# A change to a kernel

A Trainium2 kernel in raw Bass. Each change is traced through the code before it is run; then its result is given, and at the end why.

## The inputs

From the reference program:

~~~python
kernel_name = 'mk_adaln_ffn_d2_seqx_r8_b8cb38'
~~~

The reference program's inputs, by name, type and shape:

~~~text
x: float32 [8, 128, 512]
itok_B_3_7: int32 [8]
itok_B_2_6: int32 [8]
L0_cond_weight: float32 [8, 512, 512]
L0_ffn_gate_q: int32 [1792, 512]
L0_ffn_gate_absmax: float32 [14336]
L0_ffn_up_q: int32 [1792, 512]
L0_ffn_up_absmax: float32 [14336]
L0_ffn_down_q: int32 [512, 1792]
L0_ffn_down_absmax: float32 [14336]
L1_cond_W_gate: float32 [1376, 512]
L1_cond_W_up: float32 [1376, 512]
L1_cond_W_down: float32 [512, 1376]
L1_cond_A_gate: float32 [1, 16, 16, 512]
L1_cond_B_gate: float32 [1, 16, 1376, 16]
L1_cond_A_up: float32 [1, 16, 16, 512]
L1_cond_B_up: float32 [1, 16, 1376, 16]
L1_cond_A_down: float32 [1, 16, 16, 1376]
L1_cond_B_down: float32 [1, 16, 512, 16]
L1_ffn_w_gate: float32 [256, 512]
L1_ffn_s_wgate: float32 [256]
L1_ffn_w_up: float32 [256, 512]
L1_ffn_s_wup: float32 [256]
L1_ffn_w_down: float32 [512, 256]
L1_ffn_s_wdown: float32 [512]
L1_ffn_inv_gate: float32 [512]
L1_ffn_inv_up: float32 [512]
L1_ffn_inv_inter: float32 [256]
~~~

## The kernel

This version passes the check below. Parts that the changes do not touch are left out, as marked.

~~~python
from contextlib import ExitStack
import concourse.bass as bass
from concourse import mybir
ALU = mybir.AluOpType
ACT = mybir.ActivationFunctionType
AX_X = mybir.AxisListType.X
F32 = mybir.dt.float32
F32R = mybir.dt.float32r
BF16 = mybir.dt.bfloat16
I32 = mybir.dt.int32
I8 = mybir.dt.int8
P = 128
B, S, H = 8, 128, 512
T = B * S
HK = H // P
HALF = T // 2
# ... lines 17 to 21 left out
I1 = 256
IK = I1 // P
RANK = 16
R2 = 2 * RANK
LSTACK = 3 * R2
GU = HK * 2 * P
DM = MT // 2
DN = DM * P
NG = MT
ND = 2 * HK
HI, LO = 0, 1
QMAX = 127.0
# ... lines 34 to 41 left out
def build(nc, x_t, ids0, ids1, cond_w, nf_gu_q, nf_gu_s, nf_dn_q, nf_dn_s, w1_gu, w1_gu_last, w1_dn,
          lora_a, lora_b, lora_ad, lora_bd, wq_gu, wq_dn, rows, ident, rank_mask, batch_mask, out):
    n_exp0, n_exp1 = cond_w.shape[0], lora_a.shape[0]
    lora_sel = nc.dram_tensor("lora_sel", (R2, FT, B, P), F32, kind="Internal").ap()
    x1_tok = nc.dram_tensor("x1_tok", (B, P, H), F32, kind="Internal").ap()
    with ExitStack() as ctx:
# ... lines 48 to 55 left out
        def sem(name):
            return ctx.enter_context(nc.semaphore(name))
# ... lines 58 to 64 left out
        x_f = at("x_f", r_wide, [P, 4, HK, S], F32)
        cond_f = at("cond_f", r_wide + 2048 * 4, [P, 4, HK, H], F32)
        h_split = at("h_split", r_wide, [P, MT, 2, T], F32R)
        y_split = at("y_split", r_mid, [P, 2, HK, T], F32R)
        x1_split = at("x1_split", r_mid, [P, 2, HK, T], F32R)
        w_split = at("w_split", r_ring, [P, 2, 2, GU], F32R)
        stage = at("stage", r_stage, [P, 2, 2 * GU], F32)
        chunk_q = at("chunk_q", r_stage, [P, RING, GU], I32)
        chunk_f = at("chunk_f", r_stage, [P, RING, GU], F32)
# ... lines 74 to 84 left out
        wd_early = at("wd_early", o_tail + 4096 * 4, [P, 2, 2, H], F32R)
        wd_late = at("wd_late", r_mid, [P, 8, 2, H], F32R)
        wd_last = at("wd_last", o_tail, [P, 2, H], F32R)
        a_raw = at("a_raw", r_mid + 7 * T * 4, [P, B, HK * R2], F32)
        t_sel = at("t_sel", r_lut, [P, 2, T], F32)
        x1_cp = at("x1_cp", r_lut + 2048 * 4, [P, 4, H], F32)
        ad_split = at("ad_split", r_lut + 9 * I1 * 4, [P, 2, FT, B * RANK], F32R)
        ad_raw = at("ad_raw", o_tail + 4096 * 4, [P, B, FT * RANK], F32)
        td_blocks = at("td_blocks", o_tail + 1024 * 4, [P, T], F32)
        wqd_split = at("wqd_split", o_tail + 2048 * 4, [P, 2, IK, H], F32R)
        wqg_split = at("wqg_split", r_ring, [P, 2, HK, 2 * I1], F32R)
        consts = at("consts", r_lut, [P, 9 * I1], F32)
        q_t = at("q_t", r_lut + 2560 * 4, [P, 2, HK, P], F32R)
        qi_t = at("qi_t", r_lut + 4608 * 4, [P, IK, P], F32R)
        x2b = at("x2b", r_xs, [P, H], BF16)
        xsm = at("xsm", r_xs + 256 * 4, [P, 2, H], F32)
        q_b = at("q_b", r_xs + 1280 * 4, [P, 2, H], BF16)
        bd_all = at("bd_all", r_idx, [P, H], F32)
        gu_f = at("gu_f", r_stage + 1024 * 4, [P, 2, I1], F32)
        it_f = at("it_f", r_stage + 1536 * 4, [P, I1], F32)
        it_b = at("it_b", r_stage + 1792 * 4, [P, I1], BF16)
        qi_b = at("qi_b", r_stage + 1920 * 4, [P, I1], BF16)
        x1_res = at("x1_res", r_stage + 2048 * 4, [P, 2, H], F32)
        res = at("res", r_stage + 3072 * 4, [P, 2, H], F32)
# ... lines 109 to 111 left out
        quant = at("quant", region(64), [P, 2, 3], F32)
        quant_i = at("quant_i", region(32), [P, 2, 3], F32)
        batch_of = at("batch_of", region(32), [P, B], F32)
        keep = at("keep", region(32), [P, 2, 2], F32)
        ids_sb = at("ids_sb", region(64), [1, 2 * B], I32)
        ps = ctx.enter_context(nc.psum_tensor("ps", [P, 8, 512], F32))
        ps_b = [ps[:, i, :].bitcast(BF16) for i in range(8)]
        inv_gu = consts[:, 0:2 * H]
        inv_it = consts[:, 1024:1024 + I1]
        s_gu = consts[:, 1280:1280 + 2 * I1]
        s_dn = consts[:, 1792:1792 + H]
        ids_in = sem("ids_in")
        ident_in = sem("ident_in")
        mask_in = sem("mask_in")
        x_in = [sem(f"x_in{i}") for i in range(2)]
        cond_in = [sem(f"cond_in{i}") for i in range(4)]
        nf_in = [sem(f"nf_in{i}") for i in range(RING)]
        ident_done = sem("ident_done")
        pe_y, yhi, ylo = sem("pe_y"), sem("yhi"), sem("ylo")
        r_ready, lines, luts = sem("r_ready"), sem("lines"), sem("luts")
        scaled, split = sem("scaled"), sem("split")
        x1_back_f = sem("x1_back_f")
        pe_gu, pe_dn = sem("pe_gu"), sem("pe_dn")
        silu, hmul, hhi, hsplit = sem("silu"), sem("hmul"), sem("hhi"), sem("hsplit")
        x1add, x1split = sem("x1add"), sem("x1split")
        sel_done = [sem(f"sel_done{i}") for i in range(B)]
        a_in = sem("a_in")
        a_wide_done = sem("a_wide_done")
        pe_t, t_scaled, t_hi, t_lo = sem("pe_t"), sem("t_scaled"), sem("t_hi"), sem("t_lo")
        pe_x1, x1_out = sem("pe_x1"), sem("x1_out")
        x1_stored = [sem(f"x1_stored{i}") for i in range(4)]
        w1_in = [sem(f"w1_in{i}") for i in range(2)]
        w1hi, w1lo, bhi, blo = sem("w1hi"), sem("w1lo"), sem("bhi"), sem("blo")
        pe_f = sem("pe_f")
        fsilu, fmul, fhi, flo = sem("fsilu"), sem("fmul"), sem("fhi"), sem("flo")
        wd_in = [sem(f"wd_in{i}") for i in range(3)]
        wdhi, wdlo = sem("wdhi"), sem("wdlo")
        wq_in = [sem(f"wq_in{i}") for i in range(2)]
        wqhi, wqlo = sem("wqhi"), sem("wqlo")
        rows_in = sem("rows_in")
# ... lines 152 to 158 stand in the diff
        isteps, fsteps, res_done = sem("isteps"), sem("fsteps"), sem("res_done")
        stored = [sem(f"stored{i}") for i in range(2)]
        def wd(f, hl):
            if f < 2:
                return wd_early[:, f, hl, :]
            return wd_late[:, f - 2, hl, :] if f < FT - 1 else wd_last[0:FLAST, hl, :]
        def frows(f):
# ... lines 166 to 172 stand in the diff
        def _(sp):
            def nf_load(q_src, s_src, u, w):
                sp.dma_start(chunk_q[:, u, 0:w], q_src).then_inc(nf_in[u], 16)
                for half in range(2):
                    sp.dma_start(chunk_f[64 * half:64 * half + 64, u, 512:512 + w],
                                 s_src[half:half + 1, :].to_broadcast([64, w])).then_inc(nf_in[u], 16)
            def one(i):
                return bass.ds(i, 1)
            def gu_load(j, c, u):
                w = GU // 2
                cols = slice(c * w, (c + 1) * w)
                if isinstance(j, int):
                    nf_load(nf_gu_q[j, :, cols], nf_gu_s[j, :, cols], u, w)
                else:
                    nf_load(nf_gu_q[one(j), :, cols].rearrange("a p n -> (a p) n"),
                            nf_gu_s[one(j), :, cols].rearrange("a p n -> (a p) n"), u, w)
# ... lines 189 to 197 stand in the diff
                if b == 0:
                    sp.wait_ge(ids_in, 32)
# ... lines 200 to 207 stand in the diff
            for c in range(2):
                sp.wait_ge(scaled, 2 * (c + 1))
                gu_load(2, c, c)
            for c in range(2):
                sp.wait_ge(scaled, 2 * (c + 3))
                gu_load(3, c, 2 + c)
            for b in range(B):
                e = sp.value_load(ids_sb[0:1, B + b:B + b + 1], min_val=0, max_val=n_exp1 - 1)
                sp.dma_start(lora_sel[:, :, b, :], lora_b[one(e)].rearrange("a r (t f) -> (a r) t f", f=P)).then_inc(sel_done[b], 16)
                sp.dma_start(bd_all[RANK * b:RANK * (b + 1), :],
                             lora_bd[one(e)].rearrange("a p n -> (a p) n")).then_inc(bd_in, 16)
            with sp.Fori(2, NG // 2) as i:
                for u in range(RING):
                    sp.wait_ge(scaled, 2 * (RING * i + u - RING + 1))
                    gu_load(2 * i + u // 2, u % 2, u)
            for d in range(ND):
                for c in range(2):
                    g = 2 * (NG + d) + c
                    sp.wait_ge(scaled, 2 * (g - RING + 1))
                    cols = chunk(DN, c)
                    nf_load(nf_dn_q[d, :, cols], nf_dn_s[d, :, cols], g % RING, DN // 2)
# ... lines 229 to 235 left out
                if d == 4:
                    sp.wait_ge(pe_gu, 2 * NG)
# ... lines 238 to 240 left out
            def w1_load(j, slot, w_src, width):
                sp.dma_start(stage[:, slot, 0:HK * 2 * width], w_src).then_inc(w1_in[slot], 16)
                for g in range(3):
                    if width == P:
                        src = lora_sel[:, one(j)] if not isinstance(j, int) else lora_sel[:, j:j + 1]
                        sp.dma_start(stage[R2 * g:R2 * g + R2, slot, GU:2 * GU],
                                     src.rearrange("r a b f -> r (a b f)")).then_inc(w1_in[slot], 16)
                    else:
                        sp.dma_start(stage[R2 * g:R2 * g + R2, slot, GU:GU + B * width].rearrange("r (b f) -> r b f", b=B),
                                     lora_sel[:, FT - 1, :, 0:width]).then_inc(w1_in[slot], 16)
# ... lines 251 to 263 left out
            with sp.Fori(1, (FT - 1) // 2) as i:
# ... lines 265 to 283 left out
            sp.dma_start(consts[:, :], rows.to_broadcast([P, 9 * I1])).then_inc(rows_in, 16)
            sp.wait_ge(wdlo, 4)
            sp.dma_start(stage[:, 1, 0:2 * H].rearrange("p (t n) -> p t n", t=2),
                         w1_dn[8 * P:10 * P, :].rearrange("(t p) n -> p t n", p=P)).then_inc(wd_in[2], 16)
            sp.dma_start(stage[0:FLAST, 1, 2 * H:3 * H], w1_dn[10 * P:, :]).then_inc(wd_in[2], 16)
# ... lines 289 to 291 left out
            sp.dma_start(stage[:, 1, 0:IK * H], wq_dn).then_inc(wq_in[1], 16)
# ... lines 293 to 306 left out
        def _(pool):
            def nf_split(j, slot, n, c):
# ... lines 309 to 312 left out
                scale = chunk_f[:, u, 512:512 + w]
                cols = chunk(n, c)
                pool.wait_ge(luts, LUTS * (g + 1))
                pool.tensor_tensor(whole, code, scale, ALU.mult).then_inc(scaled, 1)
                if c == 0 and (not isinstance(j, int) or j >= 2):
                    if isinstance(j, int) and j >= NG + 2:
                        pool.wait_ge(pe_dn, j - NG - 1)
                    else:
                        pool.wait_ge(pe_gu, 2 * (j - 1))
                pool.tensor_tensor(w_split[:, slot, HI, cols], code, scale, ALU.mult).then_inc(scaled, 1)
                pool.wait_ge(scaled, 2 * (g + 1))
                pool.tensor_tensor(w_split[:, slot, LO, cols], whole, w_split[:, slot, HI, cols].bitcast(F32),
                                   ALU.subtract).then_inc(split, 1)
            def h_lo(j, slot, t):
                n = 2 * j + t
                cols = slice(t * HALF, (t + 1) * HALF)
                hj = h_split[:, j, :, :] if isinstance(j, int) else h_split[:, bass.ds(j, 1), :, :].rearrange("p a h n -> p (a h) n")
                pool.wait_ge(hhi, n + 1)
                pool.tensor_tensor(hj[:, LO, cols], xs[:, slot, cols], hj[:, HI, cols].bitcast(F32),
                                   ALU.subtract).then_inc(hsplit, 1)
            def x1_split_tile(o):
                for t in range(2):
                    cols = slice(t * HALF, (t + 1) * HALF)
                    n = 2 * o + t
                    x1 = xs[:, o % 2, cols] if o < HK - 1 else x1_f[:, o, cols]
                    hi, lo = x1_split[:, HI, o, cols], x1_split[:, LO, o, cols]
                    pool.wait_ge(x1add, n + 1)
                    pool.tensor_scalar(hi, x1, 1.0, 0.0, ALU.mult, ALU.add).then_inc(x1split, 1)
# ... lines 341 to 344 left out
            for j in range(2):
                nf_split(j, j, GU, 0)
                nf_split(j, j, GU, 1)
            with pool.Fori(1, NG // 2) as i:
                for par in range(2):
                    j = 2 * i + par
                    nf_split(j, par, GU, 0)
                    h_lo(j - 2, par, 0)
                    nf_split(j, par, GU, 1)
# ... lines 354 to 367 left out
        def _(act):
            def nf_lines(j, slot, n, c):
                g = 2 * j + c
                first = isinstance(j, int) and g < 1
                w = n // 2
                r = chunk_f[:, 2 * slot + c, 0:w]
                act.wait_ge(r_ready, g + 1)
                def line(dst, coef, free):
                    if free is not None and not first:
                        act.wait_ge(luts, LUTS * (g - 1) + free)
                    act.activation(dst, r, ACT.Copy, scale=coef[0], bias=coef[1]).then_inc(lines, 1)
                if not isinstance(j, int) or g >= 2:
                    act.wait_ge(split, g - 1)
                line(lut_p[:, c, 0:w], P_LINES[0], None)
                line(line_p[:, 0, 0:w], P_LINES[1], 1)
                line(lut_n[:, c, 0:w], N_LINES[0], None)
                line(line_p[:, 1, 0:w], P_LINES[2], 3)
                line(line_n[:, 0, 0:w], N_LINES[1], 4)
                line(line_p[:, 2, 0:w], P_LINES[3], 5)
                line(line_n[:, 1, 0:w], N_LINES[2], 6)
            def h_silu(j, par):
                for t in range(2):
                    n = 2 * j + t
                    act.wait_ge(pe_gu, n + 1)
                    if t == 0 and (not isinstance(j, int) or j >= 2):
                        act.wait_ge(hsplit, 2 * (j - 1))
                    act.activation(xs[:, par, t * HALF:(t + 1) * HALF], ps[:, 4 * par + 2 * t, :],
                                   ACT.Silu).then_inc(silu, 1)
            def copy(dst, src):
                return act.activation(dst, src, ACT.Copy)
            def h_hi(j, par):
                hj = h_split[:, j, :, :] if isinstance(j, int) else \
                    h_split[:, bass.ds(j, 1), :, :].rearrange("p a h n -> p (a h) n")
                for t in range(2):
# ... lines 402 to 414 stand in the diff
                nf_lines(j, j % 2, GU, 0)
                h_silu(j - 2, j % 2)
                nf_lines(j, j % 2, GU, 1)
                h_hi(j - 2, j % 2)
            with act.Fori(2, NG // 2) as i:
                for par in range(2):
                    j = 2 * i + par
                    nf_lines(j, par, GU, 0)
                    h_silu(j - 2, par)
                    nf_lines(j, par, GU, 1)
                    h_hi(j - 2, par)
            for j in range(NG, NG + 2):
                nf_lines(j, j % 2, DN, 0)
                h_silu(j - 2, j % 2)
                nf_lines(j, j % 2, DN, 1)
                h_hi(j - 2, j % 2)
            with act.Fori((NG + 2) // 2, (NG + ND) // 2) as i:
                for par in range(2):
                    nf_lines(2 * i + par, par, DN, 0)
                    nf_lines(2 * i + par, par, DN, 1)
# ... lines 435 to 437 left out
            copy(a_wide[:], a_rep).then_inc(a_wide_done, 1)
            def w1_hi(j, par, width):
# ... lines 440 to 442 left out
                n = HK * 2 * width
                copy(w_split[:, par, HI, 0:n], stage[:, par, 0:n]).then_inc(w1hi, 1)
                if isinstance(j, int) and j < 2:
                    act.wait_ge(pe_dn, ND)
                copy(b_stack[0:LSTACK, par, :, 0:width],
                     stage[0:LSTACK, par, GU:GU + B * width].rearrange("r (b f) -> r b f", b=B)).then_inc(bhi, 1)
            def w1_fill(j, par):
                return 64 * (j // 2 + 1) if isinstance(j, int) else 32 * (j - par) + 64
            def f_silu(j, par, rows_):
                for t in range(2):
# ... lines 453 to 456 left out
                    act.activation(xs[0:rows_, par, t * HALF:(t + 1) * HALF], ps[0:rows_, 4 * par + 2 * t, :],
                                   ACT.Silu).then_inc(fsilu, 1)
            def f_hi(j, par, rows_):
                aj = act_split[0:rows_, j, :, :] if isinstance(j, int) else \
                    act_split[0:rows_, bass.ds(j, 1), :, :].rearrange("p a h n -> p (a h) n")
                for t in range(2):
                    act.wait_ge(fmul, 2 * j + t + 1)
                    cols = slice(t * HALF, (t + 1) * HALF)
                    copy(aj[:, HI, cols], xs[0:rows_, par, cols]).then_inc(fhi, 1)
# ... lines 466 to 469 left out
            for g in range(2):
                for t in range(2):
                    act.activation(t_sel[0:LSTACK, g, t * HALF:(t + 1) * HALF], ps[0:LSTACK, 6 + t, :], ACT.Copy,
                                   scale=mask[0:LSTACK, g:g + 1]).then_inc(t_scaled, 1)
            act.wait_ge(t_scaled, 4)
            copy(t_stack[0:LSTACK].rearrange("r g n -> r (g n)"), t_sel[0:LSTACK].rearrange("r g n -> r (g n)")).then_inc(t_hi, 1)
# ... lines 476 to 483 left out
            copy(ad_split[:, HI].rearrange("p f (b r) -> p b f r", b=B),
                 ad_raw[:].rearrange("p b (f r) -> p b f r", r=RANK)).then_inc(adhi, 1)
            with act.Fori(2, (FT - 1) // 2) as i:
# ... lines 487 to 492 left out
            def wd_hi(f):
# ... lines 494 to 496 left out
                copy(wd(f, HI), stage[0:r, (fill + 1) % 2, (f % 4) * H:(f % 4 + 1) * H]).then_inc(wdhi, 1)
# ... lines 498 to 511 left out
            copy(wqg_split[:, HI].rearrange("p k n -> p (k n)"), stage[:, 0, :]).then_inc(wqhi, 1)
            act.wait_ge(wq_in[1], 16)
            copy(wqd_split[:, HI].rearrange("p k n -> p (k n)"), stage[:, 1, 0:IK * H]).then_inc(wqhi, 1)
            for b in range(1, B + 3):
                if b <= B:
                    act.wait_ge(pe_main, b)
                    if b >= 2:
                        act.wait_ge(qsteps, QS * (b - 1))
                    copy(x2b[:], ps[:, (b - 1) % 2, :]).then_inc(x2b_done, 1)
                if 3 <= b:
                    act.wait_ge(pe_ti, b - 2)
                    if b >= 4:
# ... lines 524 to 535 stand in the diff
        @block.vector
        def _(dve):
            def nf_r(slot, c, w, fill):
                u = 2 * slot + c
                dve.wait_ge(nf_in[u], 48 * fill)
                dve.tensor_scalar(chunk_f[:, u, 0:w], chunk_q[:, u, 0:w], -7.0, None, ALU.add).then_inc(r_ready, 1)
            def nf_lut(j, slot, n, c, n2, fill=None, between=None):
                g = 2 * j + c
                w = n // 2
                p_, n_ = lut_p[:, c, 0:w], lut_n[:, c, 0:w]
                r = chunk_f[:, 2 * slot + c, 0:w]
                dve.wait_ge(lines, LINES * g + 2)
                dve.scalar_tensor_tensor(out=p_, in0=p_, scalar=0.0, in1=line_p[:, 0, 0:w], op0=ALU.max,
                                         op1=ALU.max).then_inc(luts, 1)
                dve.wait_ge(lines, LINES * g + 3)
                dve.scalar_tensor_tensor(out=n_, in0=r, scalar=N_LINES[3][0], in1=n_, op0=ALU.mult,
                                         op1=ALU.min).then_inc(luts, 1)
                if between is not None:
                    h_mul(between, slot, 1)
                for k in range(1, 3):
                    dve.wait_ge(lines, LINES * g + 2 + 2 * k)
                    dve.wait_ge(luts, LUTS * g + 2 * k - 1)
                    dve.tensor_tensor(p_, p_, line_p[:, k, 0:w], ALU.max).then_inc(luts, 1)
                    dve.wait_ge(lines, LINES * g + 3 + 2 * k)
                    dve.wait_ge(luts, LUTS * g + 2 * k)
                    dve.tensor_tensor(n_, n_, line_n[:, k - 1, 0:w], ALU.min).then_inc(luts, 1)
                if n2:
                    nf_r(1 - slot, c, n2 // 2, (j + 1) // 2 + 1 if fill is None else fill)
                dve.wait_ge(luts, LUTS * g + 6)
                dve.scalar_tensor_tensor(out=p_, in0=n_, scalar=0.0, in1=p_, op0=ALU.min, op1=ALU.add).then_inc(luts, 1)
            def h_mul(j, par, t):
                cols = slice(t * HALF, (t + 1) * HALF)
                dve.wait_ge(silu, 2 * j + t + 1)
                dve.tensor_tensor(xs[:, par, cols], xs[:, par, cols], ps[:, 4 * par + 2 * t + 1, :],
                                  ALU.mult).then_inc(hmul, 1)
            def sub(dst, whole, hi):
# ... lines 572 to 585 stand in the diff
                    nf_lut(j, par, GU, 0, GU, i + 1 + par)
                    h_mul(j - 2, par, 0)
                    nf_lut(j, par, GU, 1, GU, i + 1 + par, between=j - 2)
            for j in range(NG - 2, NG + 2):
                n, n2 = GU if j < NG else DN, GU if j + 1 < NG else DN
                nf_lut(j, j % 2, n, 0, n2)
                h_mul(j - 2, j % 2, 0)
                nf_lut(j, j % 2, n, 1, n2, between=j - 2)
            def x1_add(o, par):
                for t in range(2):
                    cols = slice(t * HALF, (t + 1) * HALF)
                    dve.wait_ge(pe_dn, 2 * (o + 1))
                    dve.wait_ge(x_in[par], 16 * (o // 2 + 1))
                    x1 = xs[:, par, cols] if o < HK - 1 else x1_f[:, o, cols]
                    dve.tensor_tensor(x1, xs[:, par, cols], ps[:, 2 * o + t, :], ALU.add).then_inc(x1add, 1)
            for o in range(1, HK):
                more = DN if o < HK - 1 else 0
                nf_lut(NG + 2 * o, 0, DN, 0, DN)
                nf_lut(NG + 2 * o, 0, DN, 1, DN)
                nf_lut(NG + 2 * o + 1, 1, DN, 0, more)
                x1_add(o - 1, (o - 1) % 2)
                nf_lut(NG + 2 * o + 1, 1, DN, 1, more)
            dve.wait_ge(pe_dn, ND - 1)
            for o in range(HK - 1):
                dve.wait_ge(x1split, 4 * (o + 1))
                dve.tensor_tensor(x1_f[:, o, :], x1_split[:, HI, o, :].bitcast(F32), x1_split[:, LO, o, :].bitcast(F32),
                                  ALU.add).then_inc(x1_back_f, 1)
            x1_add(HK - 1, (HK - 1) % 2)
            def w1_lo(j, par, width):
                n = HK * 2 * width
                dve.wait_ge(w1hi, j + 1)
                sub(w_split[:, par, LO, 0:n], stage[:, par, 0:n], w_split[:, par, HI, 0:n]).then_inc(w1lo, 1)
                mid = slice(R2, 2 * R2)
                dve.wait_ge(bhi, j + 1)
                sub(b_stack[mid, par, :, 0:width],
                    stage[mid, par, GU:GU + B * width].rearrange("r (b f) -> r b f", b=B),
                    b_stack[mid, par, :, 0:width]).then_inc(blo, 1)
            def f_mul(j, par, rows_):
                for t in range(2):
                    cols = slice(t * HALF, (t + 1) * HALF)
                    dve.wait_ge(fsilu, 2 * j + t + 1)
                    dve.tensor_tensor(xs[0:rows_, par, cols], xs[0:rows_, par, cols],
                                      ps[0:rows_, 4 * par + 2 * t + 1, :], ALU.mult).then_inc(fmul, 1)
            def f_lo(j, par, rows_):
                aj = act_split[0:rows_, j, :, :] if isinstance(j, int) else \
                    act_split[0:rows_, bass.ds(j, 1), :, :].rearrange("p a h n -> p (a h) n")
                for t in range(2):
                    cols = slice(t * HALF, (t + 1) * HALF)
                    dve.wait_ge(fhi, 2 * j + t + 1)
                    sub(aj[:, LO, cols], xs[0:rows_, par, cols], aj[:, HI, cols]).then_inc(flo, 1)
            w1_lo(0, 0, P)
            w1_lo(1, 1, P)
            for b in range(B):
# ... lines 639 to 641 left out
                dve.tensor_copy(x1_cp[:, b % 4, :], ps[:, 4 + b % 2, :]).then_inc(x1_out, 1)
            dve.wait_ge(t_hi, 1)
            top_ = slice(2 * R2, 3 * R2)
            sub(t_stack[top_].rearrange("r g n -> r (g n)"), t_sel[top_].rearrange("r g n -> r (g n)"),
# ... lines 646 to 651 left out
            sub(ad_split[:, LO].rearrange("p f (b r) -> p b f r", b=B), ad_raw[:].rearrange("p b (f r) -> p b f r", r=RANK),
                ad_split[:, HI].rearrange("p f (b r) -> p b f r", b=B)).then_inc(adlo, 1)
            with dve.Fori(2, (FT - 1) // 2) as i:
# ... lines 655 to 660 left out
            def wd_lo(f):
# ... lines 662 to 664 left out
                sub(wd(f, LO), stage[0:r, (fill + 1) % 2, (f % 4) * H:(f % 4 + 1) * H], wd(f, HI)).then_inc(wdlo, 1)
# ... lines 666 to 677 left out
            dve.wait_ge(pe_td, 1)
            for t in range(2):
                own = batch_of[:, 4 * t:4 * t + 4].rearrange("p (b a) -> p b a", a=1).to_broadcast([P, 4, S])
                dve.tensor_tensor(td_blocks[:, t * HALF:(t + 1) * HALF].rearrange("p (b s) -> p b s", b=4),
                                  ps[:, 4 + t, :].rearrange("p (b s) -> p b s", b=4), own, ALU.mult).then_inc(td_cp, 1)
            dve.wait_ge(wqhi, 1)
            sub(wqg_split[:, LO].rearrange("p k n -> p (k n)"), stage[:, 0, :],
                wqg_split[:, HI].rearrange("p k n -> p (k n)")).then_inc(wqlo, 1)
            dve.wait_ge(wqhi, 2)
# ... lines 687 to 724 stand in the diff
                    step.then_inc(gsteps, 1)
                    if g == 0:
                        dve.wait_ge(gsteps, n0 + 1)
                        dve.engine_nop().then_inc(g_scaled, 1)
                dve.wait_ge(gsteps, n0 + 2)
                dve.wait_ge(g_silu, b + 1)
                dve.tensor_tensor(gu_f[:, 0, :], gu_f[:, 0, :], gu_f[:, 1, :], ALU.mult).then_inc(gsteps, 1)
                dve.wait_ge(gsteps, n0 + 3)
                dve.tensor_scalar(it_b[:], gu_f[:, 0, :], 10.0, -10.0, ALU.min, ALU.max).then_inc(gsteps, 1)
                dve.wait_ge(gsteps, n0 + 4)
                dve.tensor_tensor(it_f[:], it_b[:], inv_it, ALU.mult).then_inc(gsteps, 1)
                dve.wait_ge(gsteps, n0 + 5)
                if b >= 2:
                    dve.wait_ge(res_done, b - 1)
                dve.tensor_reduce(quant_i[:, b % 2, 0:1], it_f[:], AX_X, ALU.max, apply_absolute_value=True).then_inc(gsteps, 1)
                dve.wait_ge(gsteps, n0 + 6)
                dve.tensor_scalar(quant_i[:, b % 2, 1:2], quant_i[:, b % 2, 0:1], 1.0 / QMAX, 1e-8, ALU.mult, ALU.max).then_inc(gsteps, 1)
                dve.wait_ge(gsteps, n0 + 7)
                dve.reciprocal(quant_i[:, b % 2, 2:3], quant_i[:, b % 2, 1:2]).then_inc(gsteps, 1)
                dve.wait_ge(gsteps, n0 + 8)
                dve.tensor_scalar(it_f[:], it_f[:], quant_i[:, b % 2, 2:3], QMAX, ALU.mult, ALU.min).then_inc(gsteps, 1)
                dve.wait_ge(gsteps, n0 + 9)
                dve.tensor_scalar(it_f[:], it_f[:], -QMAX, ROUND, ALU.max, ALU.add).then_inc(isteps, 1)
# ... lines 748 to 751 left out
            def final(b):
# ... lines 753 to 756 left out
                dve.scalar_tensor_tensor(out=res[:, b % 2, :], in0=ps[:, 6, :], scalar=quant_i[:, b % 2, 1:2], in1=s_dn,
                                         op0=ALU.mult, op1=ALU.mult).then_inc(fsteps, 1)
                dve.wait_ge(fsteps, b + 1)
                dve.tensor_tensor(res[:, b % 2, :], res[:, b % 2, :], x1_res[:, b % 2, :], ALU.add).then_inc(res_done, 1)
            dve.wait_ge(rows_in, 16)
            for b in range(1, B + 3):
                if 0 < b <= B:
                    quantise(b - 1)
                if 2 <= b < B + 2:
                    inter(b - 2)
                if 3 <= b:
                    final(b - 3)
# ... lines 769 to 778 stand in the diff
                                c = (2 * k + g) * width
                                mm = pe.matmul(ps[0:width, bank0 + 2 * t + g, :], w[:, hw, c:c + width],
                                               src[:, hx, k, t * HALF:(t + 1) * HALF],
                                               start=(k == 0 and n == 0),
                                               stop=(lora is None and k == HK - 1 and n == 2))
                        if lora is not None:
                            if t == 0 and g == 0:
                                lora_ready()
                            for i in range(B // 2):
                                b = t * B // 2 + i
                                mm = pe.matmul(ps[0:width, bank0 + 2 * t + g, i * S:(i + 1) * S],
                                               b_stack[0:LSTACK, lora, b, 0:width],
# ... lines 791 to 813 stand in the diff
                    nf_unit(2 * i + par, par, True)
            with pe.Fori(0, HK) as o:
                for mh in range(2):
                    d = 2 * o + mh
                    pe.wait_ge(split, 2 * (NG + 1) + 2 * d)
                    if mh == 0:
                        pe.wait_ge(hmul, 2 * NG - 2)
                        pe.wait_ge(hsplit, 2 * (NG - 1))
                    else:
                        pe.wait_ge(hmul, 2 * NG)
                        pe.wait_ge(hsplit, 2 * NG)
                    for t in range(2):
                        bank = bass.ds(2 * o + t, 1)
                        for m in range(DM):
                            for n, (hw, hx) in enumerate(PASSES):
                                mm = pe.matmul(ps[:, bank, :].rearrange("p a n -> p (a n)"),
                                               w_split[:, mh, hw, m * P:(m + 1) * P],
# ... lines 831 to 833 left out
                    mm.then_inc(pe_dn, 1)
# ... lines 835 to 837 left out
            for b in range(B):
                for k in range(HK):
                    mm = pe.matmul(ps[0:LSTACK, 6 + b // 4, (b % 4) * S:(b % 4 + 1) * S],
                                   a_wide[:, b * HK + k, :, :].rearrange("p c r -> p (c r)"),
                                   x1_f[:, k, b * S:(b + 1) * S], start=(k == 0), stop=(k == HK - 1))
            mm.then_inc(pe_t, 1)
            pe.wait_ge(ident_in, 16)
            for b in range(B):
                if b >= 2:
                    pe.wait_ge(x1_out, b - 1)
                for o in range(HK):
                    mm = pe.transpose(ps[:, 4 + b % 2, o * P:(o + 1) * P], x1_f[:, o, b * S:(b + 1) * S], ident_f[:])
                mm.then_inc(pe_x1, 1)
# ... lines 851 to 854 left out
            def ffn_unit(j, par, width, freed):
# ... lines 856 to 859 left out
                if freed:
                    pe.wait_ge(fmul, 2 * (j - 1))
                gate_up(w_split[:, par], x1_split, 4 * par, width, pe_f, lora=par)
# ... lines 863 to 866 left out
            with pe.Fori(1, (FT - 1) // 2) as i:
# ... lines 868 to 870 left out
            def main(b, fs):
                for f in fs:
# ... lines 873 to 876 left out
                    for n, (ha, hw) in enumerate(PASSES):
                        pe.matmul(ps[:, b % 2, :], act_split[0:r, f, ha, b * S:(b + 1) * S], wd(f, hw),
# ... lines 879 to 881 left out
            for f in range(FT):
# ... lines 883 to 885 left out
                for t in range(2):
                    for n, (hw, ha) in enumerate(PASSES):
                        mm = pe.matmul(ps[:, 4 + t, :], ad_split[0:r, hw, f, :],
                                       act_split[0:r, f, ha, t * HALF:(t + 1) * HALF],
                                       start=(f == 0 and n == 0), stop=(f == FT - 1 and n == 2))
            mm.then_inc(pe_td, 1)
            for b in range(B + 3):
# ... lines 893 to 896 left out
                        pe.wait_ge(fmul, 2 * FT)
                    main(b, range(0, 4))
                if 3 <= b:
                    pe.wait_ge(qi_done, b - 2)
                    if b >= 4:
                        pe.wait_ge(qit_cp, b - 3)
                    for k in range(IK):
                        mm = pe.transpose(ps_b[5][:, k * P:(k + 1) * P], qi_b[:, k * P:(k + 1) * P], ident_b[:])
                    mm.then_inc(pe_ti, 1)
# ... lines 906 to 920 stand in the diff
                        pe.wait_ge(td_cp, 2)
                        pe.wait_ge(bd_in, 16 * B)
                    pe.matmul(ps[:, b % 2, :], td_blocks[:, b * S:(b + 1) * S], bd_all[:], start=False,
                              stop=True).then_inc(pe_main, 1)
                if 3 <= b:
                    pe.wait_ge(qit_cp, b - 2)
                    if b >= 4:
                        pe.wait_ge(res_done, b - 3)
                    pe.wait_ge(wqlo, 2)
                    for k in range(IK):
                        for hl in range(2):
                            mm = pe.matmul(ps[:, 6, :], qi_t[:, k, :], wqd_split[:, hl, k, :],
# ... lines 933 to 949 stand in the diff
    from concourse.bass_utils import run_bass_kernel_spmd
    v = {k: np.asarray(a) for k, a in inputs.items()}
    def gate_up_units(gate, up, width):
        parts = [w.reshape(-1, width, HK, P).transpose(0, 3, 2, 1) for w in (gate, up)]
        return np.stack(parts, axis=3).reshape(-1, P, HK * 2 * width)
    def lora_pair(gate, up):
        return np.concatenate([gate, up], axis=-1)
    full = (FT - 1) * P
    scale_parts = [v[n].reshape(MT, P, HK, 2).transpose(0, 3, 2, 1) for n in ("L0_ffn_gate_absmax", "L0_ffn_up_absmax")]
# ... lines 959 to 971 left out
    arrays = {
        "x_t": v["x"].reshape(T, H).T.reshape(HK, P, T),
        "ids0": v["itok_B_3_7"].reshape(1, B),
        "ids1": v["itok_B_2_6"].reshape(1, B),
        "cond_w": v["L0_cond_weight"].transpose(0, 2, 1).reshape(-1, HK, P, H).transpose(0, 2, 1, 3).reshape(-1, P, HK * H),
        "nf_gu_q": gate_up_units(v["L0_ffn_gate_q"], v["L0_ffn_up_q"], P),
        "nf_gu_s": np.stack(scale_parts, axis=3).reshape(MT, 2, GU),
# ... lines 979 to 987 left out
        "wq_gu": np.concatenate([v[n].T.reshape(HK, P, I1).transpose(1, 0, 2) for n in ("L1_ffn_w_gate", "L1_ffn_w_up")],
                                axis=2).reshape(P, HK * 2 * I1),
        "wq_dn": v["L1_ffn_w_down"].T.reshape(IK, P, H).transpose(1, 0, 2).reshape(P, IK * H),
# ... lines 991 to 1002 left out
    aps.append(nc.dram_tensor("out_0", (B, S, H), F32, kind="ExternalOutput").ap())
# ... lines 1004 to 1006 left out
~~~

## The check

Each version is built for the chip and then run in the instruction-level simulator with its race detector on. The run must end, and the outputs must be finite and agree with the reference within bounds. A version can fail by a data race, a semaphore race, a deadlock, NaN or inf, wrong values, a read of memory that it has not written, or a refusal by the build. The simulator fills memory that was never written with NaN and refuses most reads of bytes that still belong to an earlier tile. The race detector takes semaphore waits and drains, with what follows from them, as order. Queue order serves between TensorE's matmuls and transposes, except in the row-tile case below; on another engine it does not order a compute instruction's write after an earlier compute instruction's read, whatever the distance. It also counts as data races, when nothing orders them, two engines on one PSUM bank and 32-partition quadrant, reads included; two matmuls from different row tiles of one tiling mode into one bank and quadrant; and two Pool instructions in which different Q7 cores both read or both write the same 16 partitions, the cores being counted from each operand's start partition. A wait on an engine's compute instruction covers its earlier compute instructions. Most reads of SBUF or PSUM bytes last written under another tensor's name are refused, padding included.

## Change 1, to the kernel above

~~~diff
--- before.py
+++ after.py
@@ -152,7 +152,7 @@
         ad_in, bd_in = sem("ad_in"), sem("bd_in")
         adhi, adlo = sem("adhi"), sem("adlo")
         pe_td, td_cp, pe_main, x2b_done = sem("pe_td"), sem("td_cp"), sem("pe_main"), sem("x2b_done")
-        xm_done, qsteps, pe_tq, qt_cp = sem("xm_done"), sem("qsteps"), sem("pe_tq"), sem("qt_cp")
+        qsteps, pe_tq, qt_cp = sem("qsteps"), sem("pe_tq"), sem("qt_cp")
         pe_g, gsteps, g_scaled, g_silu = sem("pe_g"), sem("gsteps"), sem("g_scaled"), sem("g_silu")
         qi_done, pe_ti, qit_cp, pe_out = sem("qi_done"), sem("pe_ti"), sem("qit_cp"), sem("pe_out")
         x1_back = [sem(f"x1_back{i}") for i in range(2)]
@@ -166,7 +166,7 @@
             return P if f < FT - 1 else FLAST
         def chunk(n, c):
             return slice(c * n // 2, (c + 1) * n // 2)
-        QS = 11
+        QS = 14
         GS = 9
         block = ctx.enter_context(nc.Block())
         @block.sync
@@ -189,9 +189,6 @@
             sp.dma_start(ids_sb[:, 0:B], ids0).then_inc(ids_in, 16)
             sp.dma_start(ids_sb[:, B:], ids1).then_inc(ids_in, 16)
             for b in range(B):
-                if b == 4:
-                    for g in range(2, 4):
-                        gu_load(1, g - 2, g)
                 if b >= 4:
                     sp.wait_ge(pe_y, b - 3)
                 sp.dma_start(x_f[:, b % 4], x_t[:, :, b * S:(b + 1) * S].rearrange("k p s -> p k s")).then_inc(cond_in[b % 4], 16)
@@ -200,8 +197,9 @@
                 e = sp.value_load(ids_sb[0:1, b:b + 1], min_val=0, max_val=n_exp0 - 1)
                 sp.dma_start(cond_f[:, b % 4].rearrange("p k n -> p (k n)"),
                              cond_w[one(e)].rearrange("a p n -> (a p) n")).then_inc(cond_in[b % 4], 16)
-                if b in (1, 2):
-                    gu_load(0, b - 1, b - 1)
+                if b in (0, 1, 4, 5):
+                    g = b if b < 2 else b - 2
+                    gu_load(g // 2, g % 2, g)
             sp.dma_start(ident_f[:], ident).then_inc(ident_in, 16)
             sp.dma_start(mask[0:LSTACK, :], rank_mask).then_inc(mask_in, 16)
             sp.dma_start(batch_of[:], batch_mask).then_inc(mask_in, 16)
@@ -402,13 +400,20 @@
                     cols = slice(t * HALF, (t + 1) * HALF)
                     act.wait_ge(hmul, 2 * j + t + 1)
                     copy(hj[:, HI, cols], xs[:, par, cols]).then_inc(hhi, 1)
-            for i in range(2):
-                nf_lines(i, i, GU, 0)
-                nf_lines(i, i, GU, 1)
-                for b in range(4 * i, 4 * i + 4):
-                    act.wait_ge(pe_y, b + 1)
-                    copy(y_split[:, HI, :, b * S:(b + 1) * S],
-                         ps[:, b, :].rearrange("p (o s) -> p o s", o=HK)).then_inc(yhi, 1)
+            def y_hi(b):
+                act.wait_ge(pe_y, b + 1)
+                copy(y_split[:, HI, :, b * S:(b + 1) * S],
+                     ps[:, b, :].rearrange("p (o s) -> p o s", o=HK)).then_inc(yhi, 1)
+            nf_lines(0, 0, GU, 0)
+            nf_lines(0, 0, GU, 1)
+            for b in range(4):
+                y_hi(b)
+            nf_lines(1, 1, GU, 0)
+            y_hi(4)
+            y_hi(5)
+            nf_lines(1, 1, GU, 1)
+            y_hi(6)
+            y_hi(7)
             act.wait_ge(ident_in, 16)
             copy(ident_b[:], ident_f[:]).then_inc(ident_done, 1)
             for j in range(2, 4):
@@ -524,12 +529,14 @@
                         act.wait_ge(pe_out, b - 3)
                     copy(qi_t[:].rearrange("p k s -> p (k s)"), ps_b[5][:, 0:IK * P]).then_inc(qit_cp, 1)
                 if b <= B:
-                    act.wait_ge(pe_tq, b)
-                    if b >= 2:
-                        act.wait_ge(pe_g, b - 1)
-                    else:
-                        act.wait_ge(pe_td, 1)
-                    copy(q_t[:].rearrange("p g k s -> p (g k s)"), ps_b[3][:, 0:2 * HK * P]).then_inc(qt_cp, 1)
+                    for g in range(2):
+                        act.wait_ge(pe_tq, 2 * b - 1 + g)
+                        if b >= 2:
+                            act.wait_ge(pe_g, 2 * b - 3 + g)
+                        else:
+                            act.wait_ge(pe_td, 1)
+                        copy(q_t[:, g].rearrange("p k s -> p (k s)"),
+                             ps_b[3][:, g * HK * P:(g + 1) * HK * P]).then_inc(qt_cp, 1)
                 if 2 <= b <= B + 1:
                     act.wait_ge(g_scaled, b - 1)
                     act.activation(gu_f[:, 0, :], gu_f[:, 0, :], ACT.Silu).then_inc(g_silu, 1)
@@ -572,14 +579,25 @@
                 return dve.tensor_tensor(dst, whole, hi.bitcast(F32), ALU.subtract)
             nf_r(0, 0, GU // 2, 1)
             nf_r(0, 1, GU // 2, 1)
-            for i in range(2):
-                nf_lut(i, i, GU, 0, GU)
-                nf_lut(i, i, GU, 1, GU)
-                for b in range(4 * i, 4 * i + 4):
-                    dve.wait_ge(yhi, b + 1)
-                    tok = slice(b * S, (b + 1) * S)
-                    sub(y_split[:, LO, :, tok], ps[:, b, :].rearrange("p (o s) -> p o s", o=HK),
-                        y_split[:, HI, :, tok]).then_inc(ylo, 1)
+            def y_lo(b):
+                dve.wait_ge(yhi, b + 1)
+                tok = slice(b * S, (b + 1) * S)
+                sub(y_split[:, LO, :, tok], ps[:, b, :].rearrange("p (o s) -> p o s", o=HK),
+                    y_split[:, HI, :, tok]).then_inc(ylo, 1)
+            nf_lut(0, 0, GU, 0, 0)
+            nf_lut(0, 0, GU, 1, 0)
+            for b in range(4):
+                y_lo(b)
+            nf_r(1, 0, GU // 2, 1)
+            nf_lut(1, 1, GU, 0, 0)
+            y_lo(4)
+            y_lo(5)
+            nf_r(1, 1, GU // 2, 1)
+            nf_lut(1, 1, GU, 1, 0)
+            y_lo(6)
+            y_lo(7)
+            nf_r(0, 0, GU // 2, 2)
+            nf_r(0, 1, GU // 2, 2)
             with dve.Fori(1, NG // 2 - 1) as i:
                 for par in range(2):
                     j = 2 * i + par
@@ -687,38 +705,33 @@
             sub(wqd_split[:, LO].rearrange("p k n -> p (k n)"), stage[:, 1, 0:IK * H],
                 wqd_split[:, HI].rearrange("p k n -> p (k n)")).then_inc(wqlo, 1)
             def quantise(b):
-                n0 = QS * b
                 dve.wait_ge(x2b_done, b + 1)
                 for g in range(2):
-                    dve.tensor_tensor(xsm[:, g, :], x2b[:], inv_gu[:, g * H:(g + 1) * H], ALU.mult).then_inc(xm_done, 1)
-                for g in range(2):
-                    dve.wait_ge(xm_done, 2 * b + g + 1)
+                    n0 = QS * b + 7 * g
+                    dve.tensor_tensor(xsm[:, g, :], x2b[:], inv_gu[:, g * H:(g + 1) * H], ALU.mult).then_inc(qsteps, 1)
+                    dve.wait_ge(qsteps, n0 + 1)
                     dve.tensor_reduce(quant[:, g, 0:1], xsm[:, g, :], AX_X, ALU.max,
                                       apply_absolute_value=True).then_inc(qsteps, 1)
-                dve.wait_ge(qsteps, n0 + 2)
-                dve.tensor_scalar(quant[:, :, 1], quant[:, :, 0], 1.0 / QMAX, 1e-8, ALU.mult, ALU.max).then_inc(qsteps, 1)
-                dve.wait_ge(qsteps, n0 + 3)
-                dve.reciprocal(quant[:, :, 2], quant[:, :, 1]).then_inc(qsteps, 1)
-                dve.wait_ge(qsteps, n0 + 4)
-                for g in range(2):
-                    dve.tensor_scalar(xsm[:, g, :], xsm[:, g, :], quant[:, g, 2:3], QMAX, ALU.mult, ALU.min).then_inc(qsteps, 1)
-                for g in range(2):
-                    dve.wait_ge(qsteps, n0 + 5 + g)
+                    if b >= 2:
+                        dve.wait_ge(gsteps, GS * (b - 2) + 2)
+                    dve.wait_ge(qsteps, n0 + 2)
+                    scale = keep[:, b % 2, g:g + 1]
+                    dve.tensor_scalar(scale, quant[:, g, 0:1], 1.0 / QMAX, 1e-8, ALU.mult, ALU.max).then_inc(qsteps, 1)
+                    dve.wait_ge(qsteps, n0 + 3)
+                    dve.reciprocal(quant[:, g, 1:2], scale).then_inc(qsteps, 1)
+                    dve.wait_ge(qsteps, n0 + 4)
+                    dve.tensor_scalar(xsm[:, g, :], xsm[:, g, :], quant[:, g, 1:2], QMAX, ALU.mult, ALU.min).then_inc(qsteps, 1)
+                    dve.wait_ge(qsteps, n0 + 5)
                     dve.tensor_scalar(xsm[:, g, :], xsm[:, g, :], -QMAX, ROUND, ALU.max, ALU.add).then_inc(qsteps, 1)
-                if b >= 1:
-                    dve.wait_ge(pe_tq, b)
-                for g in range(2):
-                    dve.wait_ge(qsteps, n0 + 7 + g)
+                    if b >= 1:
+                        dve.wait_ge(pe_tq, 2 * b - 1 + g)
+                    dve.wait_ge(qsteps, n0 + 6)
                     dve.tensor_scalar(q_b[:, g, :], xsm[:, g, :], -ROUND, None, ALU.add).then_inc(qsteps, 1)
-                dve.wait_ge(qsteps, n0 + 10)
-                if b >= 2:
-                    dve.wait_ge(gsteps, GS * (b - 2) + 2)
-                dve.tensor_copy(keep[:, b % 2, :], quant[:, :, 1]).then_inc(qsteps, 1)
             def inter(b):
                 n0 = GS * b
-                dve.wait_ge(pe_g, b + 1)
                 dve.wait_ge(qsteps, QS * (b + 1))
                 for g in range(2):
+                    dve.wait_ge(pe_g, 2 * b + g + 1)
                     step = dve.scalar_tensor_tensor(out=gu_f[:, g, :], in0=ps[:, 4, g * I1:(g + 1) * I1],
                                                    scalar=keep[:, b % 2, g:g + 1], in1=s_gu[:, g * I1:(g + 1) * I1],
                                                    op0=ALU.mult, op1=ALU.mult)
@@ -769,10 +782,8 @@
         @block.tensor
         def _(pe):
             PASSES = [(HI, HI), (HI, LO), (LO, HI)]
-            def gate_up(w, src, bank0, width, done, lora=None, second=None):
-                for t in range(2):
-                    if t == 1 and second is not None:
-                        pe.wait_ge(second, B)
+            def gate_up(w, src, bank0, width, done, lora=None, halves=(0, 1)):
+                for t in halves:
                     for g in range(2):
                         for k in range(HK):
                             for n, (hw, hx) in enumerate(PASSES):
@@ -791,23 +802,25 @@
                                                t_stack[0:LSTACK, g, b * S:(b + 1) * S],
                                                start=False, stop=(i == B // 2 - 1))
                     mm.then_inc(done, 1)
-            with pe.Fori(0, B // 4) as i:
+            def y_batches(i):
                 for u in range(4):
                     pe.wait_ge(cond_in[u], 32 * i + 32)
-                    bank = bass.ds(4 * i + u, 1)
                     for o in range(HK):
                         for k in range(HK):
-                            mm = pe.matmul(ps[:, bank, o * S:(o + 1) * S].rearrange("p a n -> p (a n)"),
-                                           cond_f[:, u, k, o * P:(o + 1) * P], x_f[:, u, k, :],
-                                           start=(k == 0), stop=(k == HK - 1))
+                            mm = pe.matmul(ps[:, 4 * i + u, o * S:(o + 1) * S], cond_f[:, u, k, o * P:(o + 1) * P],
+                                           x_f[:, u, k, :], start=(k == 0), stop=(k == HK - 1))
                     mm.then_inc(pe_y, 1)
-            def nf_unit(j, par, freed):
+            def nf_unit(j, par, freed, halves=(0, 1)):
                 pe.wait_ge(split, 2 * (j + 1))
                 if freed:
                     pe.wait_ge(hmul, 2 * (j - 1))
-                gate_up(w_split[:, par], y_split, 4 * par, P, pe_gu, second=ylo if not freed and par == 0 else None)
+                gate_up(w_split[:, par], y_split, 4 * par, P, pe_gu, halves=halves)
+            y_batches(0)
             pe.wait_ge(ylo, B // 2)
-            nf_unit(0, 0, False)
+            nf_unit(0, 0, False, (0,))
+            y_batches(1)
+            pe.wait_ge(ylo, B)
+            nf_unit(0, 0, False, (1,))
             nf_unit(1, 1, False)
             with pe.Fori(1, NG // 2) as i:
                 for par in range(2):
@@ -906,15 +919,15 @@
                 if b < B:
                     main(b, range(4, 9))
                 if 0 < b <= B:
-                    pe.wait_ge(qsteps, QS * b)
                     pe.wait_ge(ident_done, 1)
-                    if b >= 2:
-                        pe.wait_ge(qt_cp, b - 1)
                     for g in range(2):
+                        pe.wait_ge(qsteps, QS * b - 7 * (1 - g))
+                        if b >= 2:
+                            pe.wait_ge(qt_cp, 2 * b - 3 + g)
                         for k in range(HK):
                             mm = pe.transpose(ps_b[3][:, (g * HK + k) * P:(g * HK + k + 1) * P],
                                               q_b[:, g, k * P:(k + 1) * P], ident_b[:])
-                    mm.then_inc(pe_tq, 1)
+                        mm.then_inc(pe_tq, 1)
                 if b < B:
                     main(b, range(9, FT))
                     if b == 0:
@@ -933,17 +946,17 @@
                                            start=(k == 0 and hl == 0), stop=(k == IK - 1 and hl == 1))
                     mm.then_inc(pe_out, 1)
                 if 0 < b <= B:
-                    pe.wait_ge(qt_cp, b)
                     pe.wait_ge(wqlo, 2)
                     if b >= 2:
                         pe.wait_ge(gsteps, GS * (b - 2) + 2)
                     for g in range(2):
+                        pe.wait_ge(qt_cp, 2 * b - 1 + g)
                         cols = slice(g * I1, (g + 1) * I1)
                         for k in range(HK):
                             for hl in range(2):
                                 mm = pe.matmul(ps[:, 4, cols], q_t[:, g, k, :], wqg_split[:, hl, k, cols],
                                                start=(k == 0 and hl == 0), stop=(k == HK - 1 and hl == 1))
-                    mm.then_inc(pe_g, 1)
+                        mm.then_inc(pe_g, 1)
 def kernel(**inputs):
     import numpy as np
     import concourse.bacc as bacc
~~~

### Trace

1. Hunks in order.
- Semaphores: `xm_done` is dropped, and `QS` goes 11 to 14.
- SP: the first weight loads move. `gu_load(g // 2, g % 2, g)` now runs at b = 0, 1, 4, 5 for ring slots 0 to 3.
- ACT opening: `y_hi` is interleaved with `nf_lines(1, ...)`.
- ACT tail: `q_t` is copied per g from `ps_b[3]` (bank 3), with `pe_tq`, `pe_g` and `qt_cp` counted twice per batch.
- DVE opening: `nf_r` calls become explicit and `y_lo` is interleaved.
- `quantise`: one seven-step chain per g, scales written straight to `keep`, reciprocal in `quant[:, g, 1:2]`.
- `inter`: `pe_g` is waited per g before reading bank 4.
- PE opening: `gate_up` takes `halves`; `y_batches(0)`, half of unit 0, `y_batches(1)`, other half.
- PE tail: transposes into bank 3 signal per g, and gate/up matmuls into bank 4 signal per g.

2. SP loads. Can a load come too late? At b=4 SP waits `pe_y` >= 1, which PE reaches in `y_batches(0)`, needing only `cond_in[u]` >= 32. Slots 0 and 1 are issued at b=0 and 1. Slots 2 and 3 follow b=4 and 5. Each gets three increments of 16, so 48 for fill 1. The later `gu_load(2, c, c)` still waits `scaled` 2 and 4. PE's second group needs `cond_in[u]` >= 64, for which SP needs at most `pe_y` = 4, already given.

3. Opening cycle among ACT, DVE, PE and Pool. DVE does `nf_r(0,0)` and `nf_r(0,1)`: `r_ready` = 2. ACT's `nf_lines(0)` needs 1 and 2. DVE's two `nf_lut` calls bring `luts` to 14, and Pool brings `split` to 2. ACT then does y_hi(0..3) on `pe_y` 1..4, DVE y_lo(0..3) makes `ylo` 4, and PE runs the half unit. DVE's `nf_r(1, 0, ...)` waits `nf_in[2]` >= 48 and makes `r_ready` 3, which `nf_lines(1,1,GU,0)` (g=2) needs, with `split` >= 1. Batches 4 and 5 need `pe_y` 5 and 6 from `y_batches(1)`, which sits behind only `ylo` >= 4 and `split` >= 2. Then `r_ready` 4 serves g=3, and batches 6 and 7 finish with `ylo` 8. No cycle appears.

4. Does moving `nf_r(0, c, ..., 2)` break a count or overwrite r? It makes `r_ready` 5 and 6, which j=2 wants. It waits `nf_in` >= 96, and that load waited `scaled` 2 or 4, each behind Pool's `luts` wait for that chunk. The last lut of the chunk follows all its lines, so the readers of r are done. In the loop at i=1, par=0 the fill is 2 for slot 1, as the ring needs.

5. Opening PSUM banks. `y_batches(0)` uses 0 to 3, and half 0 of unit 0 writes banks 0 and 1 after `ylo` >= 4, with `ylo` behind `yhi`. It reads tokens 0:512, batches 0 to 3, all split. `y_batches(1)` uses 4 to 7. Half 1 writes banks 2 and 3 after `ylo` >= 8, and unit 1 writes 4 to 7 after that. ACT's `h_silu(0, 0)` comes after `y_hi(7)` in its stream, and its t=0 reads bank 0 while PE's t=1 is in 2 and 3. `h_hi` overwrites the `x_f`/`cond_f` bytes only after ACT waited `pe_y` >= 8. The opening holds.

6. `quantise` counts, b=0: g=0 increments are product 1, reduce 2, keep 3, reciprocal 4, scale 5, round 6, `q_b` 7; g=1 gives 8 to 14. Each wait n0+k precedes the reader of step k. PE waits `QS * b - 7 * (1 - g)`: 7 and 14 at b=1, 105 and 112 at b=8. `keep[:, b % 2]` is rewritten after `gsteps` 9(b-2)+2, both reads of `inter(b-2)`. That inter is issued before `quantise(b)` on DVE, so there is no deadlock. `xsm` reuse: ACT's `x2b` copy at b >= 2 waits `qsteps` QS*(b-1) and `x2b_done` carries it back to DVE. Column 2 of `quant` is unread in the printed new code; the operands are [P, 1] fp32, legal.

7. `q_b` reuse: `pe_tq` 2b-1+g is the transpose of the same g for batch b-1 (b=1: 1 and 2; b=7: 13 and 14). `q_t` reuse: ACT waits `pe_g` 2b-3+g, the matmuls of the same g one batch before. These byte-level counts match.

8. Does ACT's bank 3 read overlap PE's writes? At PE's b=1, g=0 transposes fill bf16 columns 0:512 of `ps_b[3]` and raise `pe_tq` to 1. PE then waits `qsteps` >= 14 and writes columns 512:1024 for g=1. A bank is 2 KiB, 1024 bf16, so both halves are bank 3. ACT's `act.wait_ge(pe_tq, 2 * b - 1 + g)` with g=0 passes at 1 and copies columns 0:512. For order, PE's g=1 would have to wait for `qt_cp` 1, but at b=1 it has no such wait, and `qsteps` comes from DVE, which waits nothing on that copy. In the other direction ACT would need `pe_tq` 2. Neither exists. At b=2 the g=1 wait is `qt_cp` >= 2, batch 0's copies, so the same gap remains; b=8 likewise (14 against the needed 15). Same partitions, all quadrants: the PSUM page of the Trainium skill puts the collision at bank × quadrant whatever the columns, so disjoint halves do not help.

9. Bank 4, same question. PE's g=0 matmuls write `ps[:, 4, 0:256]` and raise `pe_g` to 1; g=1 waits only `qt_cp` 2 and writes columns 256:512. DVE `inter(0)` passes `pe_g` >= 1 and `qsteps` >= 14, then reads `ps[:, 4, 0:256]`. Neither wait covers the g=1 matmuls, and PE's g=1 waits nothing for `gsteps` 1. A second unordered pair of engines stands on one bank. The removed code waited for the single `pe_g` raised after both halves.

10. Accumulation in bank 4: g=1's start clears bits after g=0's group has ended, so g=0 data survives. Values themselves stay right.

11. Ranking: the opening and the counts close. The bank 3 pair (PE transpose g=1 against ACT copy g=0, batch 0) comes first, unordered on every schedule, followed by the bank 4 pair with DVE. The forecast is a data race through PSUM bank conflict.

Verdict before the run: it fails with a data race (chance of passing: 4 in 100).

### Result

The version failed with a data race.

~~~text
PsumBankConflict: PSUM bank conflict (core 0): PE WRITE(ps) and the earlier Activation READ(ps) both use PSUM bank 3, partitions 0-31, and nothing orders them: the earlier instruction is Activation instruction #461 and engine PE is only synchronized with Activation instructions through #460.
Prior Instruction I-1955 : ACT Activation wait:S[pe_td]>=1 out=[dt.float32r@q_t_80_set:[[1024, 128], [1, 512]]] in=[dt.bfloat16@ps_set+3072:[[8192, 128], [1, 512]], 0, 1, 0] func=ActivationFunctionType.Copy  update:S[qt_cp]++1
Current Instruction I-4641 :  PE Matmult wait:S[qsteps]>=14 out=[dt.bfloat16@ps_set+3584:[[8192, 128], [1, 128]]] in=[dt.bfloat16@ident_b_93_set:[[128, 128], [1, 128]], dt.bfloat16@q_b_84_set+512:[[1024, 128], [1, 128]]] start_tensor_calc=True stop_tensor_calc=True is_transpose=True tile_size=(128, 128) tile_position=(0, 0) 
~~~

## Trying a fix

Step 8 found this fault: PE's write at `ps_set+3584`, waiting only `qsteps` >= 14, is batch 0's g=1 transpose in bank 3; Activation #461, reading from +3072, is the g=0 copy into `q_t`. Step 9's bank 4 pair needs the same split by g.

~~~diff
--- before.py
+++ after.py
@@ -537,5 +537,5 @@
                             act.wait_ge(pe_td, 1)
                         copy(q_t[:, g].rearrange("p k s -> p (k s)"),
-                             ps_b[3][:, g * HK * P:(g + 1) * HK * P]).then_inc(qt_cp, 1)
+                             ps_b[3 - g][:, g * HK * P:(g + 1) * HK * P]).then_inc(qt_cp, 1)
                 if 2 <= b <= B + 1:
                     act.wait_ge(g_scaled, b - 1)
@@ -733,5 +733,5 @@
                 for g in range(2):
                     dve.wait_ge(pe_g, 2 * b + g + 1)
-                    step = dve.scalar_tensor_tensor(out=gu_f[:, g, :], in0=ps[:, 4, g * I1:(g + 1) * I1],
+                    step = dve.scalar_tensor_tensor(out=gu_f[:, g, :], in0=ps[:, 4 + 3 * g, g * I1:(g + 1) * I1],
                                                    scalar=keep[:, b % 2, g:g + 1], in1=s_gu[:, g * I1:(g + 1) * I1],
                                                    op0=ALU.mult, op1=ALU.mult)
@@ -926,5 +926,5 @@
                             pe.wait_ge(qt_cp, 2 * b - 3 + g)
                         for k in range(HK):
-                            mm = pe.transpose(ps_b[3][:, (g * HK + k) * P:(g * HK + k + 1) * P],
+                            mm = pe.transpose(ps_b[3 - g][:, (g * HK + k) * P:(g * HK + k + 1) * P],
                                               q_b[:, g, k * P:(k + 1) * P], ident_b[:])
                         mm.then_inc(pe_tq, 1)
@@ -955,5 +955,5 @@
                         for k in range(HK):
                             for hl in range(2):
-                                mm = pe.matmul(ps[:, 4, cols], q_t[:, g, k, :], wqg_split[:, hl, k, cols],
+                                mm = pe.matmul(ps[:, 4 + 3 * g, cols], q_t[:, g, k, :], wqg_split[:, hl, k, cols],
                                                start=(k == 0 and hl == 0), stop=(k == HK - 1 and hl == 1))
                         mm.then_inc(pe_g, 1)
~~~

The g=1 half moves to bank 2 for transposes and bank 7 for gate/up sums, so the early g=0 reads share no bank with PE's g=1 writes. Reuse stays ordered by `qt_cp` 2b-3+g and `gsteps` 9(b-2)+2; no count changes. Earlier users of both banks precede the `qsteps` that PE awaits. Printed tail code leaves banks 2 and 7 idle; a left-out use is unlikely. A later fault hidden by this one is the main risk. Chance of passing: 91 in 100.

The patched version passed the check.

The run confirms that the named pair is gone and that the check finds no other fault in the patched version; the patched version was not run on a chip. The patch cures the fault: each half has its own bank, no wait or count changes, and the per-g overlap stays. Its cost is banks 2 and 7. That left-out lines leave them idle there was a guess, which the pass supports. The bank 4 hunks were not tested alone.

## Why change 1 failed

The deciding rule comes from the check's text and the PSUM page of the Trainium skill: two engines on one bank and quadrant need an order, even at disjoint columns. The passing kernel raised `pe_tq` and `pe_g` once each, after both halves, and made PE wait for the whole copy before the next batch.

On a chip an overlap would raise `PSUM_COLLISION` and corrupt the read; how often it would occur was not run.

The trace in hindsight. The forecast was right, and step 8 decided it. The message names exactly the pair that it put first.

Step 9's second pair, PE g=1 against DVE's read of bank 4, follows by the same argument from the per-g `pe_g` lines. The failing run stopped earlier, so that pair was never reported. The patched version does not have it, because g=1 uses `ps[:, 4 + 3 * g, ...]`, which is bank 7. The closures in steps 2 to 7 agree with the pass, since the patch leaves their waits and counts alone.

To carry over. When one semaphore signal for a whole PSUM bank is split into one per half, check whether the consumer of the first half can now run while TensorE writes the second half of the same bank. Disjoint columns do not separate engines, so the halves need different banks, different 32-partition quadrants, or an order between the first half's read and the second half's write.
